# A change to a kernel

A Trainium2 kernel in raw Bass. Each change is traced through the code before it is run; then its result is given, and at the end why.

## The inputs

From the reference program:

~~~python
kernel_name = 'mk_adaln_d1_jaxref_r4_0bc225'
~~~

The reference program's inputs, by name, type and shape:

~~~text
L0_attn_x: float32 [8, 2048, 256]
L0_attn_w_qkv: float32 [256, 1536]
L0_attn_b_qkv: float32 [1536]
L0_attn_w_fc: float32 [512, 256]
L0_attn_b_fc: float32 [256]
L0_attn_gamma: float32 [256]
L0_attn_beta: float32 [256]
L0_ffn_W_r: float32 [256, 256]
L0_ffn_W_k: float32 [256, 256]
L0_ffn_W_v: float32 [256, 256]
L0_ffn_mu_r: float32 [256]
L0_ffn_mu_k: float32 [256]
L0_c: float32 [8, 256]
L0_wmod: float32 [256, 1536]
~~~

## The kernel

This version passes the check below. Parts that the changes do not touch are left out, as marked.

~~~python
from contextlib import ExitStack
import concourse.bass as bass
from concourse import mybir
F32 = mybir.dt.float32
ALU = mybir.AluOpType
ACT = mybir.ActivationFunctionType
AX = mybir.AxisListType.X
P = 128
def adaln_block(nc, x, w_qkv, b_qkv, w_fc, b_fc, gamma, beta, w_r, w_k, w_v, mu_r, mu_k, c, wmod, out):
    B, L, D = x.shape
    HD = w_fc.shape[0]
    DX = 64
    H = HD // DX
    KD = D // P
    NP = H // 2
    CT = 512
    CH = L // CT
    NT = CT // P
    LAST = D - 1
    QK = 2 * HD
    SM_SCALE = float(DX) ** -0.5
    EPS_LN, EPS_ATT = 1e-5, 1e-6
# ... lines 23 to 25 left out
    with ExitStack() as ctx:
        def sb(name, shape):
            return ctx.enter_context(nc.sbuf_tensor(name, shape, F32))
        def bank(name):
            return ctx.enter_context(nc.psum_tensor(name, [P, 512], F32))
        def sem(name):
            return ctx.enter_context(nc.semaphore(name))
        gram = bank("gram")
        tr = [bank(f"tr{h}") for h in range(KD)]
        att = [bank(f"att{q}") for q in range(2)]
        work = [bank(f"work{w}") for w in range(3)]
        ident = sb("ident", [P, P])
# ... lines 38 to 55 left out
        scratch = nc.dram_tensor("row_scratch", [B, 4 * D + QK + D], F32)
# ... lines 57 to 84 left out
        sq_junk = ctx.enter_context(nc.sbuf_tensor("sq_junk", [P, NT, D], mybir.dt.bfloat16))
# ... lines 86 to 103 left out
        NR = 5 * D + QK
# ... lines 105 to 130 left out
        w_copied = sem("w_copied")
        row8_stored = sem("row8_stored")
        rows_loaded = sem("rows_loaded")
        edge_loaded = sem("edge_loaded")
        now_ready = sem("now_ready")
        prep_step = sem("prep_step")
        qk_ready = sem("qk_ready")
        wv_step = sem("wv_step")
        wv_ready = sem("wv_ready")
        gram_done = sem("gram_done")
        g_up_ready = sem("g_up_ready")
        gram_turned = sem("gram_turned")
        g_ready = sem("g_ready")
        gq_done = sem("gq_done")
        gq_ready = sem("gq_ready")
        score_done = sem("score_done")
        sm_step = sem("sm_step")
        s_dif_ready = sem("s_dif_ready")
        exp_done = sem("exp_done")
        attn_ready = sem("attn_ready")
        pv_done = sem("pv_done")
        pv_ready = sem("pv_ready")
        m_done = sem("m_done")
        m_ready = sem("m_ready")
        x_loaded = [sem(f"x_loaded{j}") for j in range(CH)]
        st_a_done = sem("st_a_done")
        ag_a_step = sem("ag_a_step")
        rs_a_ready = sem("rs_a_ready")
        z_ready = sem("z_ready")
        z_turned = sem("z_turned")
        z_t_ready = sem("z_t_ready")
        xb_ready = sem("xb_ready")
        att_done = sem("att_done")
        ssq_ready = sem("ssq_ready")
        ve_o_done = sem("ve_o_done")
        rs_o_ready = sem("rs_o_ready")
        t_done = sem("t_done")
        x2_ready = sem("x2_ready")
        st_2_done = sem("st_2_done")
        ag_2_step = sem("ag_2_step")
# ... lines 171 to 174 left out
        h2_ready = sem("h2_ready")
        dif_done = sem("dif_done")
        xk_ready = sem("xk_ready")
        xr_ready = sem("xr_ready")
# ... lines 179 to 187 left out
        def wait_past(eng, semaphore, count):
            if not isinstance(count, int) or count > 0:
                eng.wait_ge(semaphore, count)
        block = ctx.enter_context(nc.Block())
        @block.sync
        def _(sp):
            def load_x(b, j):
                sp.dma_start(x_in[:, j], x_v[b, j]).then_inc(x_loaded[j], 16)
            def load_rows(b):
                src = scratch[b, 0:4 * D].partition_broadcast(P)
                sp.dma_start(rows[:].rearrange("p r d -> p (r d)"), src).then_inc(rows_loaded, 16)
                sp.dma_start(wqk_aug[P - 1:P, KD - 1, :], scratch[b, 4 * D:4 * D + QK].unsqueeze(0)).then_inc(edge_loaded, 16)
                sp.dma_start(res[P - 1:P, KD - 1, :], scratch[b, 4 * D + QK:5 * D + QK].unsqueeze(0)).then_inc(edge_loaded, 16)
            def next_x(b, j):
                sp.wait_ge(z_ready, CH * (b - 1) + j + 1)
                sp.wait_ge(xb_ready, CH * (b - 1) + j + 1)
                load_x(b, j)
            def next_rows(b):
                sp.wait_ge(xb_ready, CH * b)
                sp.wait_ge(now_ready, b)
                sp.wait_ge(m_ready, b)
                load_rows(b)
            def store_y(b, j):
                sp.wait_ge(y_ready, CH * b + j + 1)
                sp.dma_start(out_v[b, j], y[:, j % 2]).then_inc(y_stored[j % 2], 16)
            def row_steps(b):
                next_rows(b + 1)
                next_x(b + 2, 0)
                next_x(b + 2, 1)
                store_y(b, 0)
                next_x(b + 2, 2)
                next_x(b + 2, 3)
                for j in range(1, CH):
                    store_y(b, j)
            sp.dma_start(c_sb, c).then_inc(c_loaded, 16)
            sp.dma_start(wmod_sb, wmod.rearrange("(k p) n -> p k n", p=P)).then_inc(wmod_loaded, 16)
            for j in range(CH):
                load_x(0, j)
            sp.dma_start(w_ffn[:, 0], w_r.rearrange("(k p) n -> p k n", p=P)).then_inc(ffn_loaded, 16)
            sp.dma_start(w_ffn[:, 1], w_k.rearrange("(k p) n -> p k n", p=P)).then_inc(ffn_loaded, 16)
            sp.dma_start(w_ffn[:, 2], w_v.rearrange("(k p) n -> p k n", p=P)).then_inc(ffn_loaded, 16)
            sp.wait_ge(row8_ready, 1)
            sp.dma_start(scratch[:, :], row8).then_inc(row8_stored, 16)
            sp.wait_ge(row8_stored, 16)
            load_rows(0)
            for j in range(CH):
                next_x(1, j)
            row_steps(0)
            with sp.Fori(1, B - 2) as b:
                row_steps(b)
            next_rows(B - 1)
            for b in (B - 2, B - 1):
                for j in range(CH):
                    store_y(b, j)
            for s in range(2):
                sp.wait_ge(y_stored[s], 16 * B * CH // 2)
        @block.gpsimd
        def _(pool):
            def build_constants():
                nc.gpsimd.memset(ident[:], 0.0).then_inc(pool_step, 1)
                nc.gpsimd.memset(ident_c[:], -1.0 / D).then_inc(pool_step, 1)
                nc.gpsimd.memset(last_c[:], -1.0 / D).then_inc(pool_step, 1)
                pool.wait_ge(pool_step, 3)
                nc.gpsimd.affine_select(out=ident[:], in_=ident[:], compare_op=ALU.not_equal, fill=1.0, base=0,
                                        pattern=[[-1, P]], channel_multiplier=1).then_inc(ident_ready, 1)
# ... lines 253 to 264 left out
            def layernorm_factors(i, st, ag, st_done, ag_step, ready, eps):
# ... lines 266 to 274 left out
                nc.gpsimd.tensor_tensor(ag[:, 4], ag[:, 4], quarter[:], ALU.mult).then_inc(ag_step, 1)
                pool.wait_ge(ag_step, 4 * i + 3)
                nc.gpsimd.tensor_tensor(ag[:, 6], ag[:, 4], ag[:, 5], ALU.add).then_inc(ag_step, 1)
                pool.wait_ge(ag_step, 4 * i + 4)
                nc.gpsimd.tensor_tensor(ag[:, 7], ag[:, 6], neg_half[:], ALU.pow).then_inc(ready, 1)
            def rstd_a(b, j):
                layernorm_factors(CH * b + j, st_a[:, j], ag_a[:, j], st_a_done, ag_a_step, rs_a_ready, EPS_LN)
            def rstd_2(b, j):
                i, ag = CH * b + j, ag_2[:, j % 2]
                layernorm_factors(i, st_2[:, j % 2], ag, st_2_done, ag_2_step, rs_2_step, EPS_LN)
                nc.gpsimd.tensor_tensor(ag[:, 0], ag[:, 3], minus_one[:], ALU.mult).then_inc(rs_2_step, 1)
                pool.wait_ge(rs_2_step, 2 * i + 2)
                nc.gpsimd.tensor_tensor(ag[:, 1], ag[:, 0], ag[:, 7], ALU.mult).then_inc(rs_2_ready, 1)
            def rstd_o(b, j):
                i, s = CH * b + j, j % 2
                pool.wait_ge(ssq_ready, i + 1)
                nc.gpsimd.tensor_tensor(ve_o[:, s], ssq[:, s], eps_att[:], ALU.add).then_inc(ve_o_done, 1)
                pool.wait_ge(ve_o_done, i + 1)
                nc.gpsimd.tensor_tensor(rs_o[:, s], ve_o[:, s], neg_half[:], ALU.pow).then_inc(rs_o_ready, 1)
            def make_xb(b, j, first=False):
                pool.wait_ge(x_loaded[j], 16 * (b + 1))
                pool.wait_ge(rows_loaded, 16 * (b + 1))
                if not first:
                    pool.wait_ge(x2_ready, CH * (b - 1) + j + 1)
                nc.gpsimd.tensor_tensor(xb[:, j], x_in[:, j], rows[:, 2].unsqueeze(1).to_broadcast([P, NT, D]),
                                        ALU.add).then_inc(xb_ready, 1)
            def prep_wv(b):
                pool.wait_ge(rows_loaded, 16 * (b + 1))
                wait_past(pool, m_ready, b)
                nc.gpsimd.tensor_tensor(wv_mod[:], wv_t[:], rows[:, 0].unsqueeze(1).to_broadcast([P, NP, D]),
                                        ALU.mult).then_inc(wv_step, 1)
                pool.wait_ge(wv_step, b + 1)
                nc.gpsimd.tensor_tensor(wv_aug[:, :, 0:LAST], wv_mod[:, :, 0:LAST],
                                        wv_mod[:, :, LAST:D].to_broadcast([P, NP, LAST]), ALU.subtract)
                nc.gpsimd.tensor_copy(wv_aug[:, :, LAST], vb_col[:, :, b]).then_inc(wv_ready, 1)
            def add_y(b, j):
                i, s = CH * b + j, j % 2
                pool.wait_ge(ro_ready, 2 * i + 2)
                nc.gpsimd.tensor_tensor(y[:, s], y[:, s], x2[:, j], ALU.add).then_inc(y_ready, 1)
            def row_steps(b, last):
                n = b + 1
                for j in range(CH):
                    if not last and j == 0:
                        rstd_a(n, 0)
                        rstd_a(n, 1)
                    if j > 1:
                        add_y(b, j - 2)
                    rstd_o(b, j)
                    rstd_2(b, j)
                    if not last:
                        if j + 2 < CH:
                            rstd_a(n, j + 2)
                        make_xb(n, j)
                        if j == 1:
                            prep_wv(n)
                add_y(b, CH - 2)
                add_y(b, CH - 1)
            build_constants()
            for j in range(CH):
                rstd_a(0, j)
            pool.wait_ge(w_copied, 5)
            pool.wait_ge(vb_ready, 1)
            prep_wv(0)
            for j in range(CH):
                make_xb(0, j, first=True)
            row_steps(0, False)
            with pool.Fori(1, B - 1) as b:
                row_steps(b, False)
            row_steps(B - 1, True)
        @block.scalar
        def _(act):
            def load_weights():
                act.dma_start(wqkv_sb[:], w_qkv.rearrange("(k p) n -> p k n", p=P)).then_inc(wqkv_loaded, 16)
                act.dma_start(bqk8, b_qkv[0:QK].partition_broadcast(B)).then_inc(small_loaded, 16)
                act.dma_start(gamma8, gamma.partition_broadcast(B)).then_inc(small_loaded, 16)
                act.dma_start(beta8, beta.partition_broadcast(B)).then_inc(small_loaded, 16)
                act.dma_start(bfc8, b_fc.partition_broadcast(B)).then_inc(small_loaded, 16)
                act.dma_start(wqk_last[:], w_qkv[LAST, 0:QK].partition_broadcast(P)).then_inc(small_loaded, 16)
                with nc.allow_non_contiguous_dma(reason="three short vectors onto partitions"):
                    act.dma_start(bv_col[:], b_qkv[QK:3 * HD].rearrange("(n p) -> p n", p=P)).then_inc(small_loaded, 16)
                    act.dma_start(mu_col[:, 0], mu_r.rearrange("(k p) -> p k", p=P)).then_inc(small_loaded, 16)
                    act.dma_start(mu_col[:, 1], mu_k.rearrange("(k p) -> p k", p=P)).then_inc(small_loaded, 16)
                act.dma_start(wfc_c[:], w_fc.rearrange("(n p) d -> p n d", p=P)).then_inc(wfc_loaded, 16)
            def setup():
                act.wait_ge(c_turned, 1)
                nc.scalar.activation(th_c[:], work[0][:, 0:KD * B], ACT.Tanh, scale=0.5).then_inc(c_tanh, 1)
                for n, (dst, src) in enumerate([
                        (wv_t[:, 0:2], gram), (wv_t[:, 2:4], att[0]),
                        (w_ffn_t[:, 0], work[0]), (w_ffn_t[:, 1], work[1]), (w_ffn_t[:, 2], work[2])]):
                    act.wait_ge(w_turned, n + 1)
                    nc.scalar.activation(dst.rearrange("p a d -> p (a d)"), src[:], ACT.Copy).then_inc(w_copied, 1)
            def copy_z_t(b, j):
                i = CH * b + j
                for h in range(KD):
                    act.wait_ge(z_turned, 2 * i + h + 1)
                    nc.scalar.activation(z_t[:, j, h], tr[h][:], ACT.Copy).then_inc(z_t_ready, 1)
            def copy_gram(b):
                act.wait_ge(gram_done, b + 1)
                nc.scalar.activation(g_sb[:, 0], gram[:, 0:D], ACT.Copy)
                nc.scalar.activation(g_sb[:, 1, P:D], gram[:, D:D + P], ACT.Copy).then_inc(g_up_ready, 1)
            def copy_gram_low(b):
                act.wait_ge(gram_turned, b + 1)
                nc.scalar.activation(g_sb[:, 1, 0:P], gram[:, D + P:2 * D], ACT.Copy).then_inc(g_ready, 1)
            def copy_gq(b):
                for m in range(KD):
                    act.wait_ge(gq_done, 2 * b + m + 1)
                    nc.scalar.activation(gq[:, m], att[m][:], ACT.Copy).then_inc(gq_ready, 1)
            def exps(b):
                act.wait_ge(s_dif_ready, b + 1)
                nc.scalar.activation(s_exp[:], s_dif[:], ACT.Exp, scale=SM_SCALE).then_inc(exp_done, 1)
            def copy_pv(b):
                for g in range(2):
                    act.wait_ge(pv_done, 2 * b + g + 1)
                    nc.scalar.activation(pv_t[:, 2 * g:2 * g + 2].rearrange("p n d -> p (n d)"), att[g][:],
                                         ACT.Copy).then_inc(pv_ready, 1)
            def squares(b, j):
                i, s = CH * b + j, j % 2
                for t in range(NT):
                    if t % 2 == 0:
                        act.wait_ge(att_done, 2 * i + t // 2 + 1)
                    sq = nc.scalar.activation(sq_junk[:, t], att[t // 2][:, (t % 2) * D:(t % 2 + 1) * D], ACT.Square,
                                              scale=float(D) ** -0.5, accum_out=ssq[:, s, t:t + 1])
                sq.then_inc(ssq_ready, 1)
            def copy_h2(b, j):
                i = CH * b + j
                for h in range(KD):
                    act.wait_ge(z2_turned, 2 * i + h + 1)
                    nc.scalar.activation(h2t[:, h, 1 + j * CT:1 + (j + 1) * CT], tr[h][:], ACT.Identity,
                                         bias=mod_now[:, h:h + 1], scale=mod_now[:, 2 + h:3 + h]).then_inc(h2_ready, 1)
            def k_and_r(b, j):
                i = CH * b + j
                for h in range(KD):
                    act.wait_ge(k_done, 2 * i + h + 1)
                    nc.scalar.activation(k_act[:, h], work[h][:], ACT.Relu).then_inc(k_pos_ready, 1)
                act.wait_ge(k_pos_ready, 2 * i + 2)
                nc.scalar.activation(k_act[:], k_act[:], ACT.Square).then_inc(k_act_ready, 1)
                for q in range(2):
                    act.wait_ge(r_done, 2 * i + q + 1)
                    nc.scalar.activation(th_r[:, 2 * q:2 * q + 2].rearrange("p t d -> p (t d)"), work[2 - 2 * q][:],
                                         ACT.Tanh, scale=0.5).then_inc(th_ready, 1)
            def make_z2(b, j):
                i, s = CH * b + j, j % 2
                act.wait_ge(rs_2_ready, i + 1)
                for t in range(NT):
                    ins = nc.scalar.activation(z2[:, t], x2[:, j, t], ACT.Identity, bias=ag_2[:, s, 1, t:t + 1],
                                               scale=ag_2[:, s, 7, t:t + 1])
                ins.then_inc(z2_ready, 1)
            def row_steps(b, last):
                n = b + 1
                for j in range(CH):
                    squares(b, j)
                    if j:
                        copy_h2(b, j - 1)
                    if not last:
                        copy_z_t(n, j)
                        if j == CH - 1:
                            copy_gram(n)
                    if j:
                        k_and_r(b, j - 1)
                    if not last and j == CH - 1:
                        copy_gram_low(n)
                    make_z2(b, j)
                copy_h2(b, CH - 1)
                if not last:
                    copy_gq(n)
                    exps(n)
                k_and_r(b, CH - 1)
                if not last:
                    copy_pv(n)
            load_weights()
            setup()
            for j in range(CH):
                copy_z_t(0, j)
            copy_gram(0)
            copy_gram_low(0)
            copy_gq(0)
            exps(0)
            copy_pv(0)
            row_steps(0, False)
            with act.Fori(1, B - 1) as b:
                row_steps(b, False)
            row_steps(B - 1, True)
        @block.vector
        def _(dve):
            def setup():
                dve.wait_ge(c_tanh, 1)
                nc.vector.scalar_tensor_tensor(silu_u[:], th_c[:], 1.0, work[0][:, 0:KD * B], ALU.add,
                                               ALU.mult).then_inc(row8_step, 1)
                dve.wait_ge(row8_step, 1)
                nc.vector.tensor_scalar(silu[:], silu_u[:], 0.5, None, ALU.mult).then_inc(silu_ready, 1)
                dve.wait_ge(mod_done, 1)
# ... lines 466 to 473 left out
                for n, src in enumerate((work[1][0:B, 0:D], work[2][0:B, D:2 * D])):
                    size, sign = tmp8[:, 2 * n], tmp8[:, 2 * n + 1]
                    nc.vector.tensor_scalar(sign, src, -1.0, None, ALU.mult).then_inc(row8_step, 1)
                    dve.wait_ge(row8_step, steps + 1)
                    nc.vector.tensor_tensor(size, sign, src, ALU.max).then_inc(row8_step, 1)
                    dve.wait_ge(row8_step, steps + 2)
                    nc.vector.tensor_scalar(sign, src, 0.0, 2.0, ALU.is_ge, ALU.mult).then_inc(row8_step, 1)
                    nc.vector.tensor_scalar(size, size, 0.25, None, ALU.max).then_inc(row8_step, 1)
                    dve.wait_ge(row8_step, steps + 4)
                    nc.vector.scalar_tensor_tensor(size, sign, -1.0, size, ALU.add, ALU.mult).then_inc(row8_step, 1)
# ... lines 484 to 511 left out
                ins.then_inc(fc_ready, 1)
            def stats_a(b, j):
                i = CH * b + j
                dve.wait_ge(x_loaded[j], 16 * (b + 1))
                for t in range(NT):
                    ins = nc.vector.bn_stats(st_a[:, j, t], x_in[:, j, t])
                ins.then_inc(st_a_done, 1)
            def make_z(b, j, first=False):
                i = CH * b + j
                dve.wait_ge(rs_a_ready, i + 1)
                if not (first and j < 2):
                    dve.wait_ge(z_turned, 2 * (i - 2) + 2)
                for t in range(NT):
                    ins = nc.vector.tensor_scalar(z[:, j % 2, t, 0:LAST], x_in[:, j, t, 0:LAST], ag_a[:, j, 3, t:t + 1],
                                                  ag_a[:, j, 7, t:t + 1], ALU.subtract, ALU.mult)
                ins.then_inc(z_ready, 1)
            def make_x2(b, j):
                i, s = CH * b + j, j % 2
                wait_past(dve, xr_ready, i)
                dve.wait_ge(rs_o_ready, i + 1)
                for t in range(NT):
                    ins = nc.vector.scalar_tensor_tensor(t_buf[:, t], att[t // 2][:, (t % 2) * D:(t % 2 + 1) * D],
                                                         rs_o[:, s, t:t + 1], g_row[:], ALU.mult, ALU.mult)
                ins.then_inc(t_done, 1)
                dve.wait_ge(t_done, i + 1)
                dve.wait_ge(xb_ready, i + 1)
                nc.vector.tensor_tensor(x2[:, j], t_buf[:], xb[:, j], ALU.add).then_inc(x2_ready, 1)
            def stats_2(b, j):
                i, s = CH * b + j, j % 2
                dve.wait_ge(x2_ready, i + 1)
                for t in range(NT):
                    ins = nc.vector.bn_stats(st_2[:, s, t], x2[:, j, t])
                ins.then_inc(st_2_done, 1)
            def mix(b, j):
                i = CH * b + j
                dve.wait_ge(h2_ready, 2 * i + 2)
                prev = h2t[:, :, j * CT:(j + 1) * CT]
                nc.vector.tensor_tensor(dif, h2t[:, :, 1 + j * CT:1 + (j + 1) * CT], prev, ALU.subtract).then_inc(dif_done, 1)
                dve.wait_ge(dif_done, i + 1)
                for n, (dst, ready) in enumerate(((xk, xk_ready), (xr, xr_ready))):
                    for h in range(KD):
                        ins = nc.vector.scalar_tensor_tensor(dst[:, h], dif[:, h], mu_col[:, 1 - n, h:h + 1], prev[:, h],
                                                             ALU.mult, ALU.add)
                    ins.then_inc(ready, 1)
            def gate_o(b, j):
                i, s = CH * b + j, j % 2
                wait_past(dve, y_stored[s], 16 * (2 * b + j // 2))
                dve.wait_ge(th_ready, 2 * i + 2)
                for q in range(2):
                    dve.wait_ge(o_done, 2 * i + q + 1)
                    nc.vector.scalar_tensor_tensor(y[:, s, 2 * q:2 * q + 2].rearrange("p t d -> p (t d)"),
                                                   th_r[:, 2 * q:2 * q + 2].rearrange("p t d -> p (t d)"), 1.0,
                                                   work[1 + q][:], ALU.add, ALU.mult).then_inc(ro_ready, 1)
            def take_rows(b):
                nc.vector.tensor_copy(g_row[:], rows[:, 1])
                nc.vector.tensor_copy(mod_now[:], mod_col[:, 4:8, b])
                nc.vector.tensor_tensor(wvf[:], w_ffn_t[:, 2], rows[:, 3].unsqueeze(1).to_broadcast([P, KD, D]),
                                        ALU.mult).then_inc(now_ready, 1)
                dve.wait_ge(now_ready, b + 1)
            def prep_qk(b):
                dve.wait_ge(rows_loaded, 16 * (b + 1))
                nc.vector.tensor_scalar(neg_d[:], rows[:, 0, LAST:D], -1.0, None, ALU.mult).then_inc(prep_step, 1)
                nc.vector.tensor_copy(d_now[:], mod_col[:, 2:4, b]).then_inc(prep_step, 1)
                dve.wait_ge(prep_step, 4 * b + 2)
                nc.vector.tensor_scalar(wqk_l[:], wqk_last[:], neg_d[:], None, ALU.mult).then_inc(prep_step, 1)
                for k in range(KD):
                    ins = nc.vector.tensor_scalar(res_d[:, k], ident_c[:, k], d_now[:, k:k + 1], None, ALU.mult)
                ins.then_inc(prep_step, 1)
                dve.wait_ge(prep_step, 4 * b + 4)
                for k in range(KD):
                    n = P if k < KD - 1 else P - 1
                    nc.vector.scalar_tensor_tensor(wqk_aug[0:n, k], wqkv_sb[0:n, k, 0:QK], d_now[0:n, k:k + 1],
                                                   wqk_l[0:n], ALU.mult, ALU.add)
                    ins = nc.vector.scalar_tensor_tensor(res[0:n, k], last_c[0:n], neg_d[0:n], res_d[0:n, k],
                                                         ALU.mult, ALU.add)
                ins.then_inc(qk_ready, 1)
            def softmax_dif(b):
                dve.wait_ge(score_done, b + 1)
                for g in range(2):
                    lo = g * DX
                    block = gram[lo:lo + DX, :].rearrange("p (n e) -> p n e", n=NP)[:, :, lo:lo + DX]
                    nc.vector.tensor_reduce(s_max[lo:lo + DX], block, AX, ALU.max).then_inc(sm_step, 1)
                dve.wait_ge(sm_step, 4 * b + 2)
                for g in range(2):
                    lo = g * DX
                    block = gram[lo:lo + DX, :].rearrange("p (n e) -> p n e", n=NP)[:, :, lo:lo + DX]
                    ins = nc.vector.tensor_tensor(s_dif[lo:lo + DX], block,
                                                  s_max[lo:lo + DX].unsqueeze(2).to_broadcast([DX, NP, DX]), ALU.subtract)
                ins.then_inc(s_dif_ready, 1)
            def softmax_norm(b):
                dve.wait_ge(exp_done, b + 1)
                nc.vector.tensor_reduce(s_sum[:], s_exp[:], AX, ALU.add).then_inc(sm_step, 1)
                dve.wait_ge(sm_step, 4 * b + 3)
                nc.vector.reciprocal(s_inv[:], s_sum[:]).then_inc(sm_step, 1)
                dve.wait_ge(sm_step, 4 * b + 4)
                for g in range(2):
                    lo = g * DX
                    ins = nc.vector.tensor_tensor(attn[lo:lo + DX, :, lo:lo + DX], s_exp[lo:lo + DX],
                                                  s_inv[lo:lo + DX].unsqueeze(2).to_broadcast([DX, NP, DX]), ALU.mult)
                ins.then_inc(attn_ready, 1)
            def make_m(b):
                dve.wait_ge(m_done, b + 1)
                dve.wait_ge(edge_loaded, 32 * (b + 1))
                nc.vector.tensor_tensor(m_sb[:].rearrange("p k d -> p (k d)"), gram[:],
                                        res[:].rearrange("p k d -> p (k d)"), ALU.add).then_inc(m_ready, 1)
            def row_steps(b, last):
                n = b + 1
                for j in range(CH):
                    if j > 1:
                        gate_o(b, j - 2)
                    if not last:
                        if j == 0:
                            stats_a(n, 0)
                            stats_a(n, 1)
                        elif j + 1 < CH:
                            stats_a(n, j + 1)
                    if j == 0:
                        take_rows(b)
                    if not last:
                        if j == 0:
                            make_z(n, 0)
                        if j + 1 < CH and j:
                            make_z(n, j + 1)
                    if j:
                        mix(b, j - 1)
                    make_x2(b, j)
                    stats_2(b, j)
                    if not last and j == 0:
                        make_z(n, 1)
                        prep_qk(n)
                gate_o(b, CH - 2)
                mix(b, CH - 1)
                if not last:
                    softmax_dif(n)
                    softmax_norm(n)
                gate_o(b, CH - 1)
                if not last:
                    make_m(n)
            setup()
            dve.wait_ge(const_ready, 10)
            dve.wait_ge(wqkv_loaded, 16)
            dve.wait_ge(w_copied, 5)
            stats_a(0, 0)
            stats_a(0, 1)
            make_z(0, 0, first=True)
            stats_a(0, 2)
            make_z(0, 1, first=True)
            stats_a(0, 3)
            prep_qk(0)
            make_z(0, 2, first=True)
            make_z(0, 3, first=True)
            softmax_dif(0)
            softmax_norm(0)
            make_m(0)
            row_steps(0, False)
            with dve.Fori(1, B - 1) as b:
                row_steps(b, False)
            row_steps(B - 1, True)
        @block.tensor
        def _(pe):
            mm = nc.tensor.matmul
            def setup():
                pe.wait_ge(ident_ready, 1)
                pe.wait_ge(c_loaded, 16)
                for k in range(KD):
                    ins = nc.tensor.transpose(work[0][:, k * B:(k + 1) * B], c_sb[:, k * P:(k + 1) * P], ident[0:B, 0:B])
                ins.then_inc(c_turned, 1)
                pe.wait_ge(silu_ready, 1)
                pe.wait_ge(wmod_loaded, 16)
                for n in range(3):
                    for k in range(KD):
                        mm(work[n][0:B, :], silu[:, k * B:(k + 1) * B], wmod_sb[:, k, n * 512:(n + 1) * 512],
                           start=(k == 0), stop=(k == KD - 1))
                for n, m in enumerate((0, 1, 2, 3, 6, 7, 8, 9)):
                    for k in range(KD):
                        ins = mm(att[0][:, n * B:(n + 1) * B], wmod_sb[:, k, m * P:(m + 1) * P], silu[:, k * B:(k + 1) * B],
                                 start=(k == 0), stop=(k == KD - 1))
                ins.then_inc(mod_done, 1)
                pe.wait_ge(mod_col_ready, 1)
                pe.wait_ge(wqkv_loaded, 16)
                for g in range(2):
                    for k in range(KD):
                        mm(tr[g][0:B, :], mod_col[:, k, :], wqkv_sb[:, k, g * HD:(g + 1) * HD],
                           start=(k == 0), stop=(k == KD - 1))
                for p in range(NP):
                    for k in range(KD):
                        ins = mm(att[1][:, p * B:(p + 1) * B], wqkv_sb[:, k, QK + p * P:QK + (p + 1) * P], mod_col[:, k, :],
                                 start=(k == 0), stop=(k == KD - 1))
                ins.then_inc(bias_done, 1)
                for g, dst in enumerate((gram, att[0])):
                    for n in range(2):
                        p = 2 * g + n
                        for k in range(KD):
                            ins = nc.tensor.transpose(dst[:, n * D + k * P:n * D + (k + 1) * P],
                                                      wqkv_sb[:, k, QK + p * P:QK + (p + 1) * P], ident[:])
                    ins.then_inc(w_turned, 1)
                pe.wait_ge(ffn_loaded, 48)
                pe.wait_ge(row8_ready, 1)
                for n in range(3):
                    for ch in range(KD):
                        for dh in range(KD):
                            ins = nc.tensor.transpose(work[n][:, ch * D + dh * P:ch * D + (dh + 1) * P],
                                                      w_ffn[:, n, dh, ch * P:(ch + 1) * P], ident[:])
                    ins.then_inc(w_turned, 1)
            def gram_and_turn(b, j, first=False):
                i = CH * b + j
                pe.wait_ge(z_ready, i + 1)
                if j == 0 and not first:
                    pe.wait_ge(m_ready, b)
                for t in range(NT):
                    for k in range(KD):
                        ins = mm(gram[:, k * D:(k + 1) * D - k * P], z[:, j % 2, t, k * P:(k + 1) * P], z[:, j % 2, t, k * P:D],
                                 start=(j == 0 and t == 0 and k == 0), stop=(j == CH - 1 and t == NT - 1),
                                 skip_group_check=True)
                if j == CH - 1:
                    ins.then_inc(gram_done, 1)
                if first:
                    if j:
                        pe.wait_ge(z_t_ready, 2 * j)
                else:
                    wait_past(pe, h2_ready, 2 * (CH * (b - 1) + j))
                for h in range(KD):
                    for t in range(NT):
                        ins = nc.tensor.transpose(tr[h][:, t * P:(t + 1) * P], z[:, j % 2, t, h * P:(h + 1) * P], ident[:])
                    ins.then_inc(z_turned, 1)
            def attention(b, j):
                i = CH * b + j
                pe.wait_ge(m_ready, b + 1)
                pe.wait_ge(z_t_ready, 2 * i + 2)
                wait_past(pe, t_done, i)
                for q in range(2):
                    for t in (2 * q, 2 * q + 1):
                        for k in range(KD):
                            ins = mm(att[q][:, (t % 2) * D:(t % 2 + 1) * D], z_t[:, j, k, t * P:(t + 1) * P], m_sb[:, k],
                                     start=(k == 0), stop=(k == KD - 1))
                    ins.then_inc(att_done, 1)
            def turn_z2(b, j, last):
                i = CH * b + j
                pe.wait_ge(z2_ready, i + 1)
                if not last:
                    pe.wait_ge(z_t_ready, 2 * (i + CH) + 2)
                else:
                    wait_past(pe, h2_ready, 2 * i)
                for h in range(KD):
                    for t in range(NT):
                        ins = nc.tensor.transpose(tr[h][:, t * P:(t + 1) * P], z2[:, t, h * P:(h + 1) * P], ident[:])
                    ins.then_inc(z2_turned, 1)
            def ffn_in(b, j):
                i = CH * b + j
                pe.wait_ge(xk_ready, i + 1)
                wait_past(pe, th_ready, 2 * i)
                for dh in range(KD):
                    if dh == 1:
                        wait_past(pe, ro_ready, 2 * i - 1)
                    for ch in range(KD):
                        ins = mm(work[dh][:], w_ffn_t[:, 1, ch, dh * P:(dh + 1) * P], xk[:, ch], start=(ch == 0), stop=(ch == KD - 1))
                    ins.then_inc(k_done, 1)
                pe.wait_ge(xr_ready, i + 1)
                for q in range(2):
                    if q == 0:
                        wait_past(pe, ro_ready, 2 * i)
                    else:
                        pe.wait_ge(k_pos_ready, 2 * i + 1)
                    for t in (2 * q, 2 * q + 1):
                        for ch in range(KD):
                            ins = mm(work[2 - 2 * q][:, (t % 2) * D:(t % 2 + 1) * D], xr[:, ch, t * P:(t + 1) * P],
                                     w_ffn_t[:, 0, ch], start=(ch == 0), stop=(ch == KD - 1))
                    ins.then_inc(r_done, 1)
            def ffn_out(b, j):
                i = CH * b + j
                pe.wait_ge(now_ready, b + 1)
                pe.wait_ge(k_act_ready, i + 1)
                for q in range(2):
                    if q == 1:
                        pe.wait_ge(th_ready, 2 * i + 1)
                    for t in (2 * q, 2 * q + 1):
                        for ch in range(KD):
                            ins = mm(work[1 + q][:, (t % 2) * D:(t % 2 + 1) * D], k_act[:, ch, t * P:(t + 1) * P], wvf[:, ch],
                                     start=(ch == 0), stop=(ch == KD - 1))
                    ins.then_inc(o_done, 1)
            def turn_gram(b):
                pe.wait_ge(g_up_ready, b + 1)
                nc.tensor.transpose(gram[:, D + P:2 * D], g_sb[:, 0, P:D], ident[:]).then_inc(gram_turned, 1)
            def gram_q(b):
                pe.wait_ge(g_ready, b + 1)
                pe.wait_ge(qk_ready, b + 1)
                pe.wait_ge(edge_loaded, 32 * (b + 1))
                wait_past(pe, t_done, CH * b)
                for m in range(KD):
                    for k in range(KD):
                        ins = mm(att[m][:], g_sb[:, k, m * P:(m + 1) * P], wqk_aug[:, k, 0:HD], start=(k == 0), stop=(k == KD - 1))
                    ins.then_inc(gq_done, 1)
            def scores(b):
                pe.wait_ge(gq_ready, 2 * b + 2)
                for p in range(NP):
                    for m in range(KD):
                        ins = mm(gram[:, p * P:(p + 1) * P], gq[:, m, p * P:(p + 1) * P], wqk_aug[:, m, HD + p * P:HD + (p + 1) * P],
                                 start=(m == 0), stop=(m == KD - 1))
                ins.then_inc(score_done, 1)
            def wv_attn(b):
                pe.wait_ge(attn_ready, b + 1)
                pe.wait_ge(wv_ready, b + 1)
                for p in range(NP):
                    ins = mm(att[p // 2][:, (p % 2) * D:(p % 2 + 1) * D], attn[:, p], wv_aug[:, p], start=True, stop=True)
                    if p % 2:
                        ins.then_inc(pv_done, 1)
            def make_m(b):
                pe.wait_ge(pv_ready, 2 * b + 2)
                for k in range(KD):
                    for p in range(NP):
                        ins = mm(gram[:, k * D:(k + 1) * D], pv_t[:, p, k * P:(k + 1) * P], wfc_c[:, p], start=(p == 0), stop=(p == NP - 1))
                ins.then_inc(m_done, 1)
            def row_steps(b, last):
                n = b + 1
                for j in range(CH):
                    attention(b, j)
                    if j:
                        turn_z2(b, j - 1, last)
                    if not last:
                        gram_and_turn(n, j)
                    if j:
                        ffn_in(b, j - 1)
                    if not last and j == CH - 1:
                        turn_gram(n)
                    if j:
                        ffn_out(b, j - 1)
                turn_z2(b, CH - 1, last)
                if not last:
                    gram_q(n)
                    scores(n)
                ffn_in(b, CH - 1)
                if not last:
                    wv_attn(n)
                ffn_out(b, CH - 1)
                if not last:
                    make_m(n)
            setup()
            pe.wait_ge(w_copied, 5)
            for j in range(CH):
                gram_and_turn(0, j, first=True)
            turn_gram(0)
            gram_q(0)
            scores(0)
            wv_attn(0)
            pe.wait_ge(fc_ready, 1)
            make_m(0)
            row_steps(0, False)
            with pe.Fori(1, B - 1) as b:
                row_steps(b, False)
            row_steps(B - 1, True)
_INS = ['L0_attn_x', 'L0_attn_w_qkv', 'L0_attn_b_qkv', 'L0_attn_w_fc', 'L0_attn_b_fc', 'L0_attn_gamma', 'L0_attn_beta',
        'L0_ffn_W_r', 'L0_ffn_W_k', 'L0_ffn_W_v', 'L0_ffn_mu_r', 'L0_ffn_mu_k', 'L0_c', 'L0_wmod']
def kernel(**inputs):
# ... lines 865 to 870 left out
    for name in _INS:
        a = _np.ascontiguousarray(inputs[name])
        arrays[f"in_{name}_dram"] = a
        args.append(nc.dram_tensor(f"in_{name}_dram", a.shape, _mybir.dt.from_np(a.dtype), kind="ExternalInput").ap())
    shape = arrays["in_L0_attn_x_dram"].shape
    args.append(nc.dram_tensor("out_0_dram", shape, _mybir.dt.float32, kind="ExternalOutput").ap())
# ... lines 877 to 880 left out
~~~

## The check

Each version is built for the chip and then run in the instruction-level simulator with its race detector on. The run must end, and the outputs must be finite and agree with the reference within bounds. A version can fail by a data race, a semaphore race, a deadlock, NaN or inf, wrong values, a read of memory that it has not written, or a refusal by the build. The simulator fills memory that was never written with NaN and refuses most reads of bytes that still belong to an earlier tile.

## Change 1, to the kernel above

~~~diff
--- before.py
+++ after.py
@@ -137,7 +137,6 @@
         qk_ready = sem("qk_ready")
         wv_step = sem("wv_step")
         wv_ready = sem("wv_ready")
-        gram_done = sem("gram_done")
         g_up_ready = sem("g_up_ready")
         gram_turned = sem("gram_turned")
         g_ready = sem("g_ready")
@@ -158,6 +157,7 @@
         rs_a_ready = sem("rs_a_ready")
         z_ready = sem("z_ready")
         z_turned = sem("z_turned")
+        z_used = sem("z_used")
         z_t_ready = sem("z_t_ready")
         xb_ready = sem("xb_ready")
         att_done = sem("att_done")
@@ -214,8 +214,8 @@
                 next_rows(b + 1)
                 next_x(b + 2, 0)
                 next_x(b + 2, 1)
+                next_x(b + 2, 2)
                 store_y(b, 0)
-                next_x(b + 2, 2)
                 next_x(b + 2, 3)
                 for j in range(1, CH):
                     store_y(b, j)
@@ -311,24 +311,36 @@
                 i, s = CH * b + j, j % 2
                 pool.wait_ge(ro_ready, 2 * i + 2)
                 nc.gpsimd.tensor_tensor(y[:, s], y[:, s], x2[:, j], ALU.add).then_inc(y_ready, 1)
-            def row_steps(b, last):
+            def row_steps(b, near, far):
                 n = b + 1
-                for j in range(CH):
-                    if not last and j == 0:
-                        rstd_a(n, 0)
-                        rstd_a(n, 1)
-                    if j > 1:
-                        add_y(b, j - 2)
-                    rstd_o(b, j)
-                    rstd_2(b, j)
-                    if not last:
-                        if j + 2 < CH:
-                            rstd_a(n, j + 2)
-                        make_xb(n, j)
-                        if j == 1:
-                            prep_wv(n)
-                add_y(b, CH - 2)
-                add_y(b, CH - 1)
+                rstd_o(b, 0)
+                rstd_2(b, 0)
+                rstd_o(b, 1)
+                if near:
+                    make_xb(n, 0)
+                rstd_2(b, 1)
+                rstd_o(b, 2)
+                if near:
+                    make_xb(n, 1)
+                rstd_2(b, 2)
+                if near:
+                    make_xb(n, 2)
+                add_y(b, 0)
+                rstd_o(b, 3)
+                rstd_2(b, 3)
+                if near:
+                    make_xb(n, 3)
+                if far:
+                    rstd_a(n + 1, 0)
+                    rstd_a(n + 1, 1)
+                if near:
+                    prep_wv(n)
+                add_y(b, 1)
+                if far:
+                    rstd_a(n + 1, 2)
+                    rstd_a(n + 1, 3)
+                add_y(b, 2)
+                add_y(b, 3)
             build_constants()
             for j in range(CH):
                 rstd_a(0, j)
@@ -337,10 +349,13 @@
             prep_wv(0)
             for j in range(CH):
                 make_xb(0, j, first=True)
-            row_steps(0, False)
-            with pool.Fori(1, B - 1) as b:
-                row_steps(b, False)
-            row_steps(B - 1, True)
+            for j in range(CH):
+                rstd_a(1, j)
+            row_steps(0, True, True)
+            with pool.Fori(1, B - 2) as b:
+                row_steps(b, True, True)
+            row_steps(B - 2, True, False)
+            row_steps(B - 1, False, False)
         @block.scalar
         def _(act):
             def load_weights():
@@ -369,7 +384,7 @@
                     act.wait_ge(z_turned, 2 * i + h + 1)
                     nc.scalar.activation(z_t[:, j, h], tr[h][:], ACT.Copy).then_inc(z_t_ready, 1)
             def copy_gram(b):
-                act.wait_ge(gram_done, b + 1)
+                act.wait_ge(z_used, CH * (b + 1))
                 nc.scalar.activation(g_sb[:, 0], gram[:, 0:D], ACT.Copy)
                 nc.scalar.activation(g_sb[:, 1, P:D], gram[:, D:D + P], ACT.Copy).then_inc(g_up_ready, 1)
             def copy_gram_low(b):
@@ -419,28 +434,31 @@
                     ins = nc.scalar.activation(z2[:, t], x2[:, j, t], ACT.Identity, bias=ag_2[:, s, 1, t:t + 1],
                                                scale=ag_2[:, s, 7, t:t + 1])
                 ins.then_inc(z2_ready, 1)
-            def row_steps(b, last):
+            def row_steps(b, near):
                 n = b + 1
                 for j in range(CH):
                     squares(b, j)
+                    if near:
+                        copy_z_t(n, j)
+                    if j:
+                        make_z2(b, j - 1)
+                    if near and j == CH - 1:
+                        copy_gram(n)
+                    if j > 1:
+                        k_and_r(b, j - 2)
+                    if near and j == CH - 1:
+                        copy_gram_low(n)
                     if j:
                         copy_h2(b, j - 1)
-                    if not last:
-                        copy_z_t(n, j)
-                        if j == CH - 1:
-                            copy_gram(n)
-                    if j:
-                        k_and_r(b, j - 1)
-                    if not last and j == CH - 1:
-                        copy_gram_low(n)
-                    make_z2(b, j)
+                make_z2(b, CH - 1)
+                if near:
+                    copy_gq(n)
+                k_and_r(b, CH - 2)
                 copy_h2(b, CH - 1)
-                if not last:
-                    copy_gq(n)
+                if near:
                     exps(n)
+                    copy_pv(n)
                 k_and_r(b, CH - 1)
-                if not last:
-                    copy_pv(n)
             load_weights()
             setup()
             for j in range(CH):
@@ -450,10 +468,10 @@
             copy_gq(0)
             exps(0)
             copy_pv(0)
-            row_steps(0, False)
+            row_steps(0, True)
             with act.Fori(1, B - 1) as b:
-                row_steps(b, False)
-            row_steps(B - 1, True)
+                row_steps(b, True)
+            row_steps(B - 1, False)
         @block.vector
         def _(dve):
             def setup():
@@ -520,14 +538,14 @@
                 i = CH * b + j
                 dve.wait_ge(rs_a_ready, i + 1)
                 if not (first and j < 2):
-                    dve.wait_ge(z_turned, 2 * (i - 2) + 2)
+                    dve.wait_ge(z_used, i - 1)
                 for t in range(NT):
                     ins = nc.vector.tensor_scalar(z[:, j % 2, t, 0:LAST], x_in[:, j, t, 0:LAST], ag_a[:, j, 3, t:t + 1],
                                                   ag_a[:, j, 7, t:t + 1], ALU.subtract, ALU.mult)
                 ins.then_inc(z_ready, 1)
             def make_x2(b, j):
                 i, s = CH * b + j, j % 2
-                wait_past(dve, xr_ready, i)
+                wait_past(dve, xr_ready, CH * b + max(j - 1, 0))
                 dve.wait_ge(rs_o_ready, i + 1)
                 for t in range(NT):
                     ins = nc.vector.scalar_tensor_tensor(t_buf[:, t], att[t // 2][:, (t % 2) * D:(t % 2 + 1) * D],
@@ -614,39 +632,44 @@
                 dve.wait_ge(edge_loaded, 32 * (b + 1))
                 nc.vector.tensor_tensor(m_sb[:].rearrange("p k d -> p (k d)"), gram[:],
                                         res[:].rearrange("p k d -> p (k d)"), ALU.add).then_inc(m_ready, 1)
-            def row_steps(b, last):
+            def row_steps(b, near, far):
                 n = b + 1
-                for j in range(CH):
-                    if j > 1:
-                        gate_o(b, j - 2)
-                    if not last:
-                        if j == 0:
-                            stats_a(n, 0)
-                            stats_a(n, 1)
-                        elif j + 1 < CH:
-                            stats_a(n, j + 1)
-                    if j == 0:
-                        take_rows(b)
-                    if not last:
-                        if j == 0:
-                            make_z(n, 0)
-                        if j + 1 < CH and j:
-                            make_z(n, j + 1)
-                    if j:
-                        mix(b, j - 1)
-                    make_x2(b, j)
-                    stats_2(b, j)
-                    if not last and j == 0:
-                        make_z(n, 1)
-                        prep_qk(n)
-                gate_o(b, CH - 2)
-                mix(b, CH - 1)
-                if not last:
+                take_rows(b)
+                make_x2(b, 0)
+                stats_2(b, 0)
+                if near:
+                    make_z(n, 2)
+                make_x2(b, 1)
+                stats_2(b, 1)
+                mix(b, 0)
+                if near:
+                    make_z(n, 3)
+                make_x2(b, 2)
+                stats_2(b, 2)
+                if near:
+                    prep_qk(n)
+                mix(b, 1)
+                gate_o(b, 0)
+                make_x2(b, 3)
+                stats_2(b, 3)
+                if far:
+                    for j in range(2):
+                        stats_a(n + 1, j)
+                    for j in range(2):
+                        make_z(n + 1, j)
+                mix(b, 2)
+                gate_o(b, 1)
+                if far:
+                    for j in range(2, CH):
+                        stats_a(n + 1, j)
+                if near:
                     softmax_dif(n)
                     softmax_norm(n)
-                gate_o(b, CH - 1)
-                if not last:
+                mix(b, 3)
+                gate_o(b, 2)
+                if near:
                     make_m(n)
+                gate_o(b, 3)
             setup()
             dve.wait_ge(const_ready, 10)
             dve.wait_ge(wqkv_loaded, 16)
@@ -663,10 +686,15 @@
             softmax_dif(0)
             softmax_norm(0)
             make_m(0)
-            row_steps(0, False)
-            with dve.Fori(1, B - 1) as b:
-                row_steps(b, False)
-            row_steps(B - 1, True)
+            for j in range(CH):
+                stats_a(1, j)
+            make_z(1, 0)
+            make_z(1, 1)
+            row_steps(0, True, True)
+            with dve.Fori(1, B - 2) as b:
+                row_steps(b, True, True)
+            row_steps(B - 2, True, False)
+            row_steps(B - 1, False, False)
         @block.tensor
         def _(pe):
             mm = nc.tensor.matmul
@@ -713,9 +741,19 @@
                             ins = nc.tensor.transpose(work[n][:, ch * D + dh * P:ch * D + (dh + 1) * P],
                                                       w_ffn[:, n, dh, ch * P:(ch + 1) * P], ident[:])
                     ins.then_inc(w_turned, 1)
-            def gram_and_turn(b, j, first=False):
+            def turn_and_gram(b, j, first=False):
                 i = CH * b + j
                 pe.wait_ge(z_ready, i + 1)
+                if first or j == 1:
+                    wait_past(pe, z_t_ready, 2 * i)
+                elif j == 0:
+                    wait_past(pe, h2_ready, 2 * CH * (b - 1))
+                else:
+                    pe.wait_ge(h2_ready, 2 * (CH * (b - 1) + j - 1))
+                for h in range(KD):
+                    for t in range(NT):
+                        ins = nc.tensor.transpose(tr[h][:, t * P:(t + 1) * P], z[:, j % 2, t, h * P:(h + 1) * P], ident[:])
+                    ins.then_inc(z_turned, 1)
                 if j == 0 and not first:
                     pe.wait_ge(m_ready, b)
                 for t in range(NT):
@@ -723,17 +761,7 @@
                         ins = mm(gram[:, k * D:(k + 1) * D - k * P], z[:, j % 2, t, k * P:(k + 1) * P], z[:, j % 2, t, k * P:D],
                                  start=(j == 0 and t == 0 and k == 0), stop=(j == CH - 1 and t == NT - 1),
                                  skip_group_check=True)
-                if j == CH - 1:
-                    ins.then_inc(gram_done, 1)
-                if first:
-                    if j:
-                        pe.wait_ge(z_t_ready, 2 * j)
-                else:
-                    wait_past(pe, h2_ready, 2 * (CH * (b - 1) + j))
-                for h in range(KD):
-                    for t in range(NT):
-                        ins = nc.tensor.transpose(tr[h][:, t * P:(t + 1) * P], z[:, j % 2, t, h * P:(h + 1) * P], ident[:])
-                    ins.then_inc(z_turned, 1)
+                ins.then_inc(z_used, 1)
             def attention(b, j):
                 i = CH * b + j
                 pe.wait_ge(m_ready, b + 1)
@@ -748,8 +776,8 @@
             def turn_z2(b, j, last):
                 i = CH * b + j
                 pe.wait_ge(z2_ready, i + 1)
-                if not last:
-                    pe.wait_ge(z_t_ready, 2 * (i + CH) + 2)
+                if not last and j < CH - 1:
+                    pe.wait_ge(z_t_ready, 2 * (i + 1 + CH) + 2)
                 else:
                     wait_past(pe, h2_ready, 2 * i)
                 for h in range(KD):
@@ -825,30 +853,33 @@
                 n = b + 1
                 for j in range(CH):
                     attention(b, j)
-                    if j:
-                        turn_z2(b, j - 1, last)
                     if not last:
-                        gram_and_turn(n, j)
-                    if j:
-                        ffn_in(b, j - 1)
+                        turn_and_gram(n, j)
+                    if j > 1:
+                        ffn_in(b, j - 2)
                     if not last and j == CH - 1:
                         turn_gram(n)
                     if j:
-                        ffn_out(b, j - 1)
-                turn_z2(b, CH - 1, last)
+                        turn_z2(b, j - 1, last)
+                    if j > 1:
+                        ffn_out(b, j - 2)
                 if not last:
                     gram_q(n)
+                ffn_in(b, CH - 2)
+                if not last:
                     scores(n)
+                turn_z2(b, CH - 1, last)
+                ffn_out(b, CH - 2)
+                if not last:
+                    wv_attn(n)
                 ffn_in(b, CH - 1)
                 if not last:
-                    wv_attn(n)
+                    make_m(n)
                 ffn_out(b, CH - 1)
-                if not last:
-                    make_m(n)
             setup()
             pe.wait_ge(w_copied, 5)
             for j in range(CH):
-                gram_and_turn(0, j, first=True)
+                turn_and_gram(0, j, first=True)
             turn_gram(0)
             gram_q(0)
             scores(0)
~~~

### Trace

1. Hunks, in order.
- Semaphores: `gram_done` goes, `z_used` arrives.
- SP: `next_x(b + 2, 2)` moves ahead of `store_y(b, 0)`.
- Pool: `row_steps` is unrolled; `rstd_a` runs for row n+1 (`far`), and `prep_wv`, `make_xb` and `add_y` move. `rstd_a(1, j)` is added, and row B-2 is peeled.
- ACT: `copy_gram` waits on `z_used`; `make_z2`, `k_and_r` and `copy_h2` move later (`z2`, `k_act`, `th_r`, `h2t`, `tr`).
- DVE: `make_z` waits `z_used`, `i - 1`; `make_x2` waits `CH * b + max(j - 1, 0)`; the row is reordered; row 1 statistics and two z chunks come before row 0.
- PE: transposes precede the gram, with new `tr` waits; `turn_z2` has a new threshold; the FFN lags one chunk more.

2. Do all uses of the old names go? `copy_gram` now waits `z_used`, `CH * (b + 1)`, and every `gram_and_turn` call is renamed. `z_used` rises once per chunk, on the last gram matmul, with PE as its only producer. Row 0 gives 4, row 1 gives 8, so the count is exact.

3. Can z be overwritten early? `make_z` for chunk i fills slot j%2 after `z_used >= i-1`, meaning chunks 0..i-2 are finished. The Trainium skill (TensorE page) states that matmuls start and complete in program order. The transposes are earlier than the gram, so both readers are covered. For i=2 the wait is 1, for i=4 it is 3, for i=5 it is 4. Closed.

4. The two `tr` banks. PE order in row b (n=b+1) is T(n,0), T(n,1), Z2(0), T(n,2), Z2(1), T(n,3), Z2(2), Z2(3).
- T(n,0) waits `h2_ready` 2·CH·b, the copies of Z2(b-1,3).
- T(n,1) waits `z_t_ready` 2i, the copies of T(n,0).
- T(n,2) and T(n,3) wait `h2_ready` 2(4b+1) and 2(4b+2), the copies of Z2(0) and Z2(1).
- Z2(j), j<3, waits `z_t_ready` 2(i+1+CH)+2, the copies of T(n,j+1). Z2(3) waits `h2_ready` 2i, the copies of Z2(2).
- The last row waits 2i throughout, the copies of the preceding Z2.

5. One threshold vanishes: for n=1, `wait_past(pe, h2_ready, 0)` emits nothing, while T(0,3) may still be unread. Before it, `attention(0, 0)` waits `m_ready` 1. That needs `m_done`, whose PE instructions follow `pv_ready` 2, which ACT raises in `copy_pv(0)` after all `copy_z_t(0, j)`. So the bank is read out by then.

6. `t_buf` and `dif`. `dif` is named without a slice, and its allocation is left out; a shared buffer would explain the `xr_ready` wait. Tested as if shared: x2(0) and x2(1) need all mixes of row b-1, count 4b. x2(2) follows mix(0) and waits 4b+1. x2(3) follows mix(1) and waits 4b+2. Each mix follows a `stats_2` that waited `x2_ready`, so `t_buf` has been read.

7. mix(2) is now followed by mix(3) with no `make_x2` between them. Does anything order the old `dif` reads? mix(3) waits `h2_ready` for chunk 3. ACT runs `k_and_r(2)` before `copy_h2(3)`, and it waits `r_done` for chunk 2, which PE issued after `xr_ready` for chunk 2. The last row keeps the same chain. It also frees `xk` and `xr`, because each `copy_h2(j)` follows `k_and_r(j-1)`.

8. Other single buffers on ACT. `make_z2(j)` follows `copy_h2(j-1)`, which waited both `z2_turned` increments, so `z2` is free. `k_and_r(j)` needs `k_done` from `ffn_in(j)`, issued after `ffn_out(j-1)`, so `k_act` is free. `th_r` is protected by `r_done`, behind `ro_ready` 2i.

9. `ag_2` alternates two slots. `rstd_2(2)` overwrites slot 0, read by `make_z2(0)`. Pool first passed `rstd_o(2)`, waiting `ssq_ready` from squares(2), which ACT issues after `make_z2(0)`. For `st_2`, x2(2) needs `rs_o_ready` of chunk 2, which pool gives after `rstd_2(0)`. Next row, `squares(n, 0)` follows `make_z2(b, 3)`.

10. Early row n+1 statistics. `stats_a(n+1, 0)` overwrites `st_a[:, 0]`; `make_z(n, 3)` has already waited `rs_a_ready` for the whole of row n. Pool's write of `ag_a[:, j]` waits on statistics issued after the old `make_z(n, j)`. That wait sits inside `layernorm_factors`, partly left out; its body is unchanged. `x_in` is reloaded only after both `z_ready` and `xb_ready` of the old chunk.

11. `take_rows`, `x2` and `y`. `take_rows(n)` follows mix(b,3) and `gate_o(b, 3)`, so `mod_now` and `wvf` are free, the latter by `o_done`. `x2[:, j]` is rewritten after `rs_o_ready`, which follows every `add_y(b, ...)` on pool and, through `ssq_ready`, every `make_z2(b, ...)`. Gates still wait `y_stored`.

12. Does the new order deadlock? Mid row: `attention(2)` needs `t_done` of x2(1). T(n,2) needs h2(0), whose transpose precedes it. `ffn_in(0)` needs mix(0); `k_and_r(0)` then lets `ffn_out(0)` and `copy_h2(1)` run. gate_o(0) lets add_y(0) run, and pool reaches rstd_o(3). x2(3) follows. SP has loaded x chunks 0..2 of row n+1 before `store_y(b, 0)`, whose xb(n,2) precedes add_y(0). make_xb(n,3) precedes `rstd_a(n+1, ...)`.

13. Tail of the row. `ffn_in(1)` waits for `k_pos_ready`; ACT runs `copy_gram` first, needing only T(n,3), already issued. `gram_q` runs, ACT copies it, `k_and_r(2)` meets `ffn_in(2)`, then scores. turn_z2(3) precedes `wv_attn`, so `copy_h2(3)` and then `exps` can proceed. gate_o(2) precedes DVE `make_m`, as `ffn_in(3)` needs `ro_ready` 5 and 6. `copy_pv` follows `wv_attn` and precedes `k_and_r(3)`, matching PE. No cycle.

14. Ends. Before row 0, DVE finishes `make_m(0)`, then `stats_a(1, j)`; x of row 1 needs `make_xb(0, j)`, which pool issues before `rstd_a(1, j)`. The `far` work reaches row B-1 at b=B-3, the last loop trip. Row B-2 does no far work and row B-1 no near work; DVE, pool and SP agree.

15. Gram, att and rows. T(n+1,0) writes gram after `m_ready`; scores follow `g_ready`. `gram_q` waits `t_done` CH·n, so att is read. `load_rows` waits xb, now and m counts, and moved `prep_wv` ends before m. Each closes on its wait.

16. Nothing found fails. The riskiest access is T(1,0) into `tr` without its own wait, closed by `pe.wait_ge(m_ready, b + 1)` in `attention`. The remaining doubt is aliasing in unprinted allocations. The forecast is a pass.

Verdict before the run: it passes the check (chance of passing: 85 in 100).

### Result

The version passed the check.

## Why change 1 passed

A near version deadlocked:

~~~text
DeadlockException: Deadlock detected!
simulate(): machine quiescent with 61 timeline(s) still parked — deadlock:
  core 0 I-1147: parked on SemWait { wait: SyncWait { sync_type: semaphore, id: 156, ant_name: Some("att_done"), wait_mode: sem_ge_imm, wait_value: Some(5), wait_reg: None }, receive_overhead_ns: 8 }
  core 0 I-1748: parked on SemWait { wait: SyncWait { sync_type: semaphore, id: 171, ant_name: Some("xr_ready"), wait_mode: sem_ge_imm, wait_value: Some(1), wait_reg: None }, receive_overhead_ns: 11 }
[cut]
~~~

From that version to this one:

~~~diff
--- before.py
+++ after.py
@@ -546,5 +546,5 @@
             def make_x2(b, j):
                 i, s = CH * b + j, j % 2
-                wait_past(dve, xr_ready, i)
+                wait_past(dve, xr_ready, CH * b + max(j - 1, 0))
                 dve.wait_ge(rs_o_ready, i + 1)
                 for t in range(NT):
~~~

The version holds because `make_x2` waits only for mixes that its own vector queue has already issued. The new order puts `make_x2(b, 1)` ahead of `mix(b, 0)`. With `wait_past(dve, xr_ready, CH * b + max(j - 1, 0))`, chunks 0 and 1 both ask for 4b, the mixes of earlier rows. Chunk 2 asks for 4b+1 after `mix(b, 0)`, and chunk 3 for 4b+2 after `mix(b, 1)`. In row 0 the first two counts are 0, so no wait is emitted.

The near version asked for `i`. At b=0, j=1 that is `xr_ready` >= 1, but only `mix(0, 0)`, queued behind it on the same engine, can supply the first increment. The message's wait on `xr_ready` with `wait_value: Some(1)` matches this. The wait on `att_done` for 5 is likely `squares(0, 2)`: 2·2 + 0 + 1 = 5. `attention(0, 2)` needs `t_done` 2, which the blocked `make_x2(0, 1)` would give.

The rule comes from the code: an in-order queue cannot pass a wait whose only increment stands later on it. The Trainium skill's PSUM page calls the VectorE queue strict FIFO. In the earlier kernel `mix(b, j - 1)` preceded `make_x2(b, j)`, so the old count was reachable.

On a chip. No chip run of this version is shown, and a pass in the simulator leaves that open.

The trace in hindsight. The forecast was right. Step 6 decided it, with "x2(0) and x2(1) need all mixes of row b-1, count 4b", then 4b+1 and 4b+2; step 12 continues the order through x2(3). Neither step states that the old count would have blocked x2(1) on the later `mix(b, 0)`. The pass settles, in the simulator, the doubts about `tr` reuse in step 5, cycles in steps 12 and 13, and unprinted aliasing in step 16. Step 6 rested on a guess that `t_buf` and `dif` share memory, their allocations being left out; step 10 rested on the partly left-out `layernorm_factors`.

To carry over. When work is reordered on an in-order engine queue, recount every wait whose increments come from that same queue: each threshold must be reachable from instructions issued before it, and the last reader of any reused buffer must still be covered, by that wait, by another one or by an explicit drain.
